# A change to a kernel

A Trainium2 kernel in raw Bass. Each change is traced through the code before it is run; then its result is given, and at the end why.

## The inputs

From the reference program:

~~~python
kernel_name = 'mk_metaformer_d2_conv_nhwc256_r4_c0e1d2'
~~~

The reference program's inputs, by name, type and shape:

~~~text
x: float32 [32, 16, 16, 64]
L0_conv_w1: float32 [3, 3, 64, 64]
L0_conv_b1: float32 [64]
L0_conv_w2: float32 [3, 3, 64, 64]
L0_conv_b2: float32 [64]
L0_ffn_router_w: float32 [8, 64]
L0_ffn_w1: float32 [8, 64, 64]
L0_ffn_b1: float32 [8, 64]
L0_ffn_w2: float32 [8, 64, 64]
L0_ffn_b2: float32 [8, 64]
L1_conv_Wd: float32 [8, 64, 64]
L1_conv_Wc: float32 [64, 512]
L1_conv_bc: float32 [64]
L1_ffn_Wr: float32 [64, 8]
L1_ffn_br: float32 [8]
L1_ffn_W1: float32 [8, 64, 64]
L1_ffn_b1: float32 [8, 64]
L1_ffn_g1: float32 [8, 64]
L1_ffn_be1: float32 [8, 64]
L1_ffn_m1: float32 [8, 64]
L1_ffn_v1: float32 [8, 64]
L1_ffn_W2: float32 [8, 64, 64]
L1_ffn_b2: float32 [8, 64]
L1_ffn_g2: float32 [8, 64]
L1_ffn_be2: float32 [8, 64]
L1_ffn_m2: float32 [8, 64]
L1_ffn_v2: float32 [8, 64]
L1_ffn_Wo: float32 [8, 64, 64]
L1_ffn_bo: float32 [8, 64]
~~~

## The kernel

This version passes the check below. Parts that the changes do not touch are left out, as marked.

~~~python
from contextlib import ExitStack
import concourse.bass as bass
from concourse import mybir
ALU = mybir.AluOpType
ACT = mybir.ActivationFunctionType
AX = mybir.AxisListType
F32 = mybir.dt.float32
F32R = mybir.dt.float32r
P = 128
B, H, W, C = 32, 16, 16, 64
E = 8
T = 4
NP = B // 2
KP = E // 2
CH = P * T
NB = NP // 2
T2 = 2 * T
NG = 4
GP = NP // NG
M = H * W
PADH, PADW = H + 2, W + 2
EPS_C, EPS_T, EPS_BN = 1e-6, 1e-5, 1e-3
ROUNDS = 3
DIRECTIONS = [(0, -1), (1, -1), (1, 0), (1, 1), (0, 1), (-1, 1), (-1, 0), (-1, -1)]
VECS = ["L1_ffn_b1", "L1_ffn_g1", "L1_ffn_be1", "L1_ffn_m1", "L1_ffn_v1",
        "L1_ffn_b2", "L1_ffn_g2", "L1_ffn_be2", "L1_ffn_m2", "L1_ffn_v2"]
ROW = {name: KP * n for n, name in enumerate(VECS)}
ROW_GB1 = KP * len(VECS)
ROW_GB2 = ROW_GB1 + 1
ROW_BC = ROW_GB1 + 2
ROW_ROUTER = ROW_GB1 + 4
ROW_B1 = ROW_ROUTER + E
NROWS = ROW_B1 + E
def wait(eng, sem, value):
    if isinstance(value, int) and value <= 0:
        return
    eng.wait_ge(sem, value)
def rep(ap, axis, n):
    shape = list(ap.shape)
    shape[axis] = n
    return ap.broadcast_to(shape)
def metaformer_kernel(nc, a, out):
    ctx = ExitStack()
    with ctx:
        def sb(name, shape, dt=F32):
            return ctx.enter_context(nc.sbuf_tensor(name, shape, dt))
        sems = {}
        def sem(name):
            sems[name] = ctx.enter_context(nc.semaphore(name))
            return sems[name]
        pair = [ctx.enter_context(nc.psum_tensor(f"pair{i}", [P, 2, 512], F32)) for i in range(4)]
# ... lines 52 to 126 left out
        cw = sb("cw", [P, T2 * E])
        cT = sb("cT", [T2 * E, 2, P])
        c_dram = nc.dram_tensor("c_dram", [NB, 2, E, CH], F32)
        xp = sb("xp", [P, 2, PADH, 2, PADW])
        cvs = sb("cvs", [P, 2, 2, 2, P])
        ln_sum = sb("ln_sum", [P, 2, 2, T2])
        ln_var = sb("ln_var", [P, 2, 2, T2])
        ln_rstd = sb("ln_rstd", [P, 2, 2, T2])
        ln_c = sb("ln_c", [P, 2, 2, T2, C])
        ln_x = sb("ln_x", [P, 2, 2, T2, C])
        xT_flat = xT[:, :, :, :].rearrange("p g c n -> p (g c n)")
        ln_sq = [xT_flat[:, T2 * (C + 1) * st:T2 * (C + 1) * (st + 1)].rearrange("p (t c) -> p t c", c=C + 1) for st in range(2)]
        fsum = sb("fsum", [P, T2, C])
        feat = xT_flat[:, 10 * P:12 * P].rearrange("p (j n) -> p j n", n=C)
        featT = xT_flat[0:C, 12 * P:16 * P]
        fl = sb("fl", [P, 4, T, E])
        fm = sb("fm", [P, 4, T])
        whl = sb("whl", [P, T, 2, E], F32R)
        wT = sb("wT", [2 * E, T * P], F32R)
        wspread = ln_x[:, :, :, :, :].rearrange("p s v t c -> p (s v) (t c)").rearrange("p k (u t n) -> p k u t n", u=2, t=T)
        b2sel = sb("b2sel", [P, KP, 2, E])
        u16 = sb("u16", [2 * E, C])
        ctab = sb("ctab", [P, T * C])
        S = sem
        x_in = [S(f"x_in{g}") for g in range(NG)]
        x_first = [S(f"x_first{half}") for half in range(2)]
        w_gate, w_moe, w_conv, w_ffn, w_vec = S("w_gate"), S("w_moe"), S("w_conv"), S("w_ffn"), S("w_vec")
        consts, consts_v, zeroed = S("consts"), S("consts_v"), S("zeroed")
        vecs_ready, cols_ready = S("vecs_ready"), S("cols_ready")
        neg_shift_dup = S("neg_shift_dup")
        w_hi, router_ready, f2_scaled, b2_sel = (S(n) for n in ("w_hi", "router_ready", "f2_scaled", "b2_sel"))
        own_zero = S("own_zero")
        bn_step, bn_pow, s2_spread = S("bn_step"), S("bn_pow"), S("s2_spread")
        conv_wT, conv_wTs, conv_v, conv_vs = S("conv_wT"), S("conv_wTs"), S("conv_v"), S("conv_vs")
        tok_slot_stats = S("tok_slot_stats")
        tok_mean_var = S("tok_mean_var")
        tok_quarter_var = S("tok_quarter_var")
        tok_half_std = S("tok_half_std")
        tok_inv_std = S("tok_inv_std")
        tok_var_over = S("tok_var_over")
        tok_twice_std = S("tok_twice_std")
        tok_rstd_ready = S("tok_rstd_ready")
        tok_bias_ready = S("tok_bias_ready")
        tok_share_1 = S("tok_share_1")
        tok_share = S("tok_share")
        tok_normed_scalar = S("tok_normed_scalar")
        tok_centred_pool = S("tok_centred_pool")
        tok_normed_pool = S("tok_normed_pool")
        rows_T = S("rows_T")
        rows_T_copied = S("rows_T_copied")
        trace_done = S("trace_done")
        trace_ready = S("trace_ready")
        rtrace_ready = S("rtrace_ready")
        trace_scaled = S("trace_scaled")
        root_trace = S("root_trace")
        gram_done = S("gram_done")
        A_ready = S("A_ready")
        ones_set = S("ones_set")
        ns_square = [S(f"ns_square{g}") for g in range(NG)]
        ns_q = [S(f"ns_q{g}") for g in range(NG)]
        ns_cube = [S(f"ns_cube{g}") for g in range(NG)]
        ns_p = [S(f"ns_p{g}") for g in range(NG)]
        third_vec = S("third_vec")
        third_applied = S("third_applied")
        fourth_vec = S("fourth_vec")
        y_terms = S("y_terms")
        y_ready = S("y_ready")
        conv1_done = S("conv1_done")
        conv1_relu = S("conv1_relu")
        conv2_done = S("conv2_done")
        conv2_tanh = S("conv2_tanh")
        gate_rows_ready = S("gate_rows_ready")
        gate_in_psum = S("gate_in_psum")
        gate_ready = S("gate_ready")
        first_x1 = S("first_x1")
        gated = S("gated")
        x1_ready = S("x1_ready")
        moe_slot_stats = S("moe_slot_stats")
        moe_mean_var = S("moe_mean_var")
        moe_var_eps = S("moe_var_eps")
        moe_rstd_ready = S("moe_rstd_ready")
        moe_centred = S("moe_centred")
        moe_normed = S("moe_normed")
        moe_residual = S("moe_residual")
        tok_T = S("tok_T")
        tok_T_copied = S("tok_T_copied")
        logits_done = S("logits_done")
        route_step = S("route_step")
        route_tanh = S("route_tanh")
        c_T = S("c_T")
        bias_in = S("bias_in")
        c_copied = S("c_copied")
        c_written = S("c_written")
        c_spread = [S(f"c_spread{k}") for k in range(KP)]
        hidden_done = S("hidden_done")
        hidden_gelu = S("hidden_gelu")
        hidden_scaled = S("hidden_scaled")
        second_done = S("second_done")
        moe_y_copied = S("moe_y_copied")
        moe_y_back = S("moe_y_back")
        moe_added = S("moe_added")
        ln_summed = [S(f"ln_summed{st}") for st in range(2)]
        ln_centred = [S(f"ln_centred{st}") for st in range(2)]
        ln_squared = [S(f"ln_squared{st}") for st in range(2)]
        ln_var_ready = [S(f"ln_var_ready{st}") for st in range(2)]
        ln_rstd_ready = [S(f"ln_rstd_ready{st}") for st in range(2)]
        ln_normed = [S(f"ln_normed{st}") for st in range(2)]
        ln_last_normed, ln_eps = S("ln_last_normed"), S("ln_eps")
        mix_T = S("mix_T")
        mix_padded = S("mix_padded")
        conv_done = S("conv_done")
        conv_copied = S("conv_copied")
        mix_back_done = S("mix_back_done")
        mix_added = S("mix_added")
        ffn_T = S("ffn_T")
        ffn_T_copied = S("ffn_T_copied")
        batch_sum = S("batch_sum")
        rt_tensor = S("rt_tensor")
        rt_logits = S("rt_logits")
        rt_vector = S("rt_vector")
        rt_scalar = S("rt_scalar")
        rt_exp_table = S("rt_exp_table")
        rt_spread = S("rt_spread")
        rt_copied_vector = S("rt_copied_vector")
        rt_copied_scalar = S("rt_copied_scalar")
        const_added = S("const_added")
        layer1_done = S("layer1_done")
        layer1_relu = S("layer1_relu")
        layer2_done = S("layer2_done")
        layer2_scaled = S("layer2_scaled")
        layer3_done = S("layer3_done")
        ffn_y_copied = S("ffn_y_copied")
        ffn_y_back = S("ffn_y_back")
        ffn_added = S("ffn_added")
        stored = S("stored")
        x_dram = a["x"].rearrange("b h w c -> (b h w c)").rearrange("(i p n) -> p i n", p=P, n=T * C)
        o_dram = out.rearrange("b h w c -> (b h w c)").rearrange("(i p n) -> p i n", p=P, n=T * C)
        def blk(t, b):
            return t[:, bass.ds(2 * b, 2), :].rearrange("p i (t c) -> p (i t) c", c=C)
        COL_TRACE, COL_THIRD, COL_FOURTH, COL_C1, COL_C2 = 272, 288, 292, 296, 300
        SCALAR_SLOTS = 10
        THIRD = [2.25 ** k / 3.0 for k in range(ROUNDS + 2)]
        def halves(j):
            return slice(C * j, C * (j + 1))
        def group(g):
            return slice(GP * g, GP * (g + 1))
        def state(g, n):
            return bank[g][:, 0:GP * (C + 1)].rearrange("p (i c) -> p i c", c=C + 1)[:, :, 0:n]
        block = ctx.enter_context(nc.Block())
        @block.sync
        def _(sp):
            for half in range(2):
                first = slice(GP // 2 * half, GP // 2 * (half + 1))
                sp.dma_start(x[:, first, :], x_dram[:, first, :]).then_inc(x_first[half], 16)
            for g in range(1, NG):
                sp.dma_start(x[:, GP * g:GP * (g + 1), :], x_dram[:, GP * g:GP * (g + 1), :]).then_inc(x_in[g], 16)
            sp.wait_ge(zeroed, 2)
            for name in VECS:
                sp.dma_start(vec_rows[ROW[name]:ROW[name] + KP, :],
                             a[name].rearrange("(k two) h -> k (two h)", two=2)).then_inc(w_vec, 16)
            for half in range(2):
                s = slice(C * half, C * (half + 1))
                sp.dma_start(vec_rows[ROW_GB1:ROW_GB1 + 1, s], a["L0_conv_b1"].rearrange("(a c) -> a c", a=1)).then_inc(w_vec, 16)
                sp.dma_start(vec_rows[ROW_GB2:ROW_GB2 + 1, s], a["L0_conv_b2"].rearrange("(a c) -> a c", a=1)).then_inc(w_vec, 16)
                sp.dma_start(vec_rows[ROW_ROUTER:ROW_B1, s], a["L0_ffn_router_w"]).then_inc(w_vec, 16)
                sp.dma_start(vec_rows[ROW_B1:NROWS, s], a["L0_ffn_b1"]).then_inc(w_vec, 16)
                sp.dma_start(vec_rows[ROW_BC:ROW_BC + 1, s], a["L1_conv_bc"].rearrange("(a c) -> a c", a=1)).then_inc(w_vec, 16)
            for half in range(2):
                s = slice(C * half, C * (half + 1))
                sp.dma_start(wd[s, :, :], a["L1_conv_Wd"].rearrange("(k two) c e -> two c k e", two=2)[half]).then_inc(w_conv, 16)
            sp.dma_start(wc[:, :, :], a["L1_conv_Wc"].rearrange("o (d e) -> o d e", d=8)).then_inc(w_conv, 16)
            for half in range(2):
                s = slice(C * half, C * (half + 1))
                sp.dma_start(gw1[s, :], a["L0_conv_w1"][1, 1]).then_inc(w_gate, 16)
                sp.dma_start(gw2[s, :], a["L0_conv_w2"][1, 1]).then_inc(w_gate, 16)
            for half in range(2):
                s = slice(C * half, C * (half + 1))
                sp.dma_start(w1f[s, :].rearrange("p (e h) -> p e h", e=E), a["L0_ffn_w1"].rearrange("e c h -> c e h")).then_inc(w_moe, 16)
                sp.dma_start(w2[s, :, :], a["L0_ffn_w2"].rearrange("e h c -> h e c")).then_inc(w_moe, 16)
            for th in range(2):
                for it in range(T):
                    first = T * E * th + it
                    sp.dma_start(b2m[first:first + T * (E - 1) + 1:T, T * th + it, :], a["L0_ffn_b2"]).then_inc(w_moe, 16)
            for half in range(2):
                s = slice(C * half, C * (half + 1))
                sp.dma_start(f1f[s, :].rearrange("p (e h) -> p e h", e=E), a["L1_ffn_W1"].rearrange("e c h -> c e h")).then_inc(w_ffn, 16)
                sp.dma_start(f2[s, :, :], a["L1_ffn_W2"].rearrange("(k two) h o -> two h k o", two=2)[half]).then_inc(w_ffn, 16)
                sp.dma_start(fo[s, :, :], a["L1_ffn_Wo"].rearrange("(k two) h c -> two h k c", two=2)[half]).then_inc(w_ffn, 16)
                sp.dma_start(fo2[s, :, :], a["L1_ffn_Wo"].rearrange("e h c -> h e c")).then_inc(w_ffn, 16)
            for part in range(2):
                sp.dma_start(bo[E * part:E * (part + 1), :], a["L1_ffn_bo"]).then_inc(w_ffn, 16)
            sp.dma_start(wr[:, :], a["L1_ffn_Wr"]).then_inc(w_ffn, 16)
            sp.dma_start(br[:, :], rep(a["L1_ffn_br"].rearrange("(a e) -> a e", a=1), 0, P)).then_inc(w_ffn, 16)
            for b in range(NB):
                sp.wait_ge(c_copied, b + 1)
                sp.dma_start(c_dram.ap()[b].rearrange("h e (r n) -> (h e r) n", r=T), cT[:, b % 2, :]).then_inc(c_written, 16)
                sp.wait_ge(c_written, 16 * (b + 1))
                for k in range(KP):
                    wait(sp, hidden_scaled, KP * (b - 2) + k + 1)
                    wait(sp, c_spread[k], 32 * b)
                    for th in range(2):
                        sp.dma_start(spread[b % 2][halves(th), 2 * k:2 * k + 2, :, :].rearrange("p e i n -> p (e i n)"),
                                     rep(c_dram.ap()[b, th, 2 * k:2 * k + 2].rearrange("(a e) n -> a (e n)", a=1), 0, C)).then_inc(c_spread[k], 16)
            for b in range(NB):
                sp.wait_ge(ffn_added, b + 1)
                sp.dma_start(o_dram[:, 2 * b:2 * b + 2, :], x[:, 2 * b:2 * b + 2, :]).then_inc(stored, 16)
            sp.wait_ge(stored, 16 * NB)
        R_U16, R_FEAT, R_FEATT, R_LOG, R_MAX, R_SUB, R_SUM, R_REC, R_W, R_WH, R_WL, R_CTAB = range(1, 13)
        W_GATE, W_VEC, W_MOE, W_CONV, W_FFN = 64, 16 * (len(VECS) + 10), 16 * 12, 48, 16 * 12
        def pair_of(product, n):
            if product == "layer1":
                at = 2 * n - 1 + max(0, (n - 3) // 4) if n else 0
            elif product == "layer2":
                at = 2 * n + 2 + max(0, (n - 2) // 4)
            else:
                at = 9 * n + 13
            return pair[(3, 1, 0)[at % 3]]
        @block.gpsimd
        def _(pool):
            g = nc.gpsimd
            g.memset(neg_half[:, :], -0.5).then_inc(consts, 1)
            g.memset(pos_half[:, :], 0.5).then_inc(consts, 1)
            g.memset(vec_rows[:, :], 0.0).then_inc(zeroed, 1)
            g.memset(b2m[:, :, :], 0.0).then_inc(zeroed, 1)
            g.memset(ident[:, :], 0.0).then_inc(consts, 1)
            g.memset(half_ident[:, :], 0.0).then_inc(consts, 1)
            g.memset(half_mean[:, :], 0.0).then_inc(consts, 1)
            g.memset(sel_f[:, :, :], 0.0).then_inc(consts, 1)
            g.memset(same_img[:, :], 0.0).then_inc(consts, 1)
            for e in range(E):
                g.memset(rank[:, :].rearrange("p (h e r) -> p h e r", h=2, e=E)[:, :, e, :], float(E - e)).then_inc(consts, 1)
            pool.wait_ge(consts, 15)
            g.memset(same_img[0:C, 0:C], 1.0).then_inc(consts, 1)
            pool.wait_ge(consts, 16)
            g.memset(same_img[C:P, C:P], 1.0).then_inc(consts, 1)
            pool.wait_ge(consts, 17)
            def fill(tile, value, base, pattern):
                return g.affine_select(out=tile, in_=tile, compare_op=ALU.not_equal, fill=value, base=base,
                                       pattern=pattern, channel_multiplier=1)
            fill(ident[:, :], 1.0, 0, [[-1, P]]).then_inc(consts, 1)
            n = 18
            for tile, value, step in ((half_ident, 0.5, (0, -C)), (half_mean, 1.0 / B, (0, -C, C))):
                for base in step:
                    pool.wait_ge(consts, n)
                    fill(tile[:, :], value, base, [[-1, tile.shape[1]]]).then_inc(consts, 1)
                    n += 1
            for base in (0, -E):
                pool.wait_ge(consts, n)
                fill(sel_f[:, :, :].rearrange("p k (u h) -> p k u h", u=2), 1.0, base, [[-2, KP], [-1, 2], [0, C]]).then_inc(consts, 1)
                n += 1
            pool.wait_ge(zeroed, 2)
            def tok_norm_pool(gr):
                slots = slice(SCALAR_SLOTS, 16)
                rows = x[:, group(gr), :].rearrange("p i (t c) -> p (i t) c", c=C)[:, slots, :]
                normed = xn[:, group(gr), :].rearrange("p i (t c) -> p (i t) c", c=C)[:, slots, :]
                over = lambda col: rep(col.rearrange("p (n o) -> p n o", o=1), 2, C)
                pool.wait_ge(tok_mean_var, gr + 1)
                g.tensor_tensor(normed, rows, over(mv2[:, gr % 2, slots, 0]), ALU.subtract).then_inc(tok_centred_pool, 1)
                pool.wait_ge(tok_centred_pool, gr + 1)
                pool.wait_ge(tok_rstd_ready, gr + 1)
                g.tensor_tensor(normed, normed, over(tok_rstd[:, gr % 2, slots]), ALU.mult).then_inc(tok_normed_pool, 1)
            def root_of_trace(gr):
                pool.wait_ge(trace_scaled, gr + 1)
                g.tensor_tensor(root[:, group(gr)], trm[:, group(gr)], pos_half[:, 0:GP], ALU.pow).then_inc(root_trace, 1)
            tok_norm_pool(0)
            tok_norm_pool(1)
            root_of_trace(0)
            tok_norm_pool(2)
            root_of_trace(1)
            tok_norm_pool(3)
            g.memset(xp[:, :, :, :, :], 0.0).then_inc(consts_v, 1)
            g.memset(router[:, :, :], 0.0).then_inc(consts_v, 1)
            g.memset(fsum[:, :, :], 0.0).then_inc(consts_v, 1)
            pool.wait_ge(consts_v, 3)
            root_of_trace(2)
            root_of_trace(3)
            pool.wait_ge(cols_ready, 1)
            col = lambda name: cols[:, ROW[name]:ROW[name] + KP]
            for i, n in enumerate("12"):
                g.tensor_scalar(bn_t[:, 2 * i, :], col("L1_ffn_v" + n), EPS_BN, None, ALU.add).then_inc(bn_step, 1)
            for i in range(2):
                pool.wait_ge(bn_step, i + 1)
                g.tensor_tensor(bn_t[:, 2 * i + 1, :], bn_t[:, 2 * i, :], neg_half[:, 0:KP], ALU.pow).then_inc(bn_pow, 1)
            for i, (n, bn) in enumerate((("1", bn1), ("2", bn2))):
                pool.wait_ge(bn_pow, i + 1)
                k = 2 + 4 * i
                g.tensor_tensor(bn[:, 0, :], bn_t[:, 2 * i + 1, :], col("L1_ffn_g" + n), ALU.mult).then_inc(bn_step, 1)
                g.tensor_tensor(bn_t[:, 2 * i, :], col("L1_ffn_b" + n), col("L1_ffn_m" + n), ALU.subtract).then_inc(bn_step, 1)
                pool.wait_ge(bn_step, k + 2)
# ... lines 416 to 438 left out
            def moe_sub(b):
                if b >= NB:
                    return
                pool.wait_ge(moe_normed, b)
                g.tensor_tensor(xc[:, :, :], blk(x, b), rep(mv[:, 0:T2, 0].rearrange("p (n o) -> p n o", o=1), 2, C),
                                ALU.subtract).then_inc(moe_centred, 1)
# ... lines 445 to 453 left out
            def moe_resid(b):
                if b >= NB:
                    return
                pool.wait_ge(moe_normed, b + 1)
                xb = blk(x, b).rearrange("p (i t) c -> p t i c", i=2)
                g.tensor_tensor(xb, xb, xnb[:, b % 2].rearrange("p (t i) c -> p t i c", i=2), ALU.add).then_inc(moe_residual, 1)
# ... lines 460 to 480 left out
            def ln_scale(st, b):
                pool.wait_ge(ln_var_ready[st], b + 1)
                wait(pool, ln_normed[st], b - 1)
                g.tensor_tensor(ln_rstd[:, st, b % 2, :], ln_var[:, st, b % 2, :], neg_half[:, 0:T2], ALU.pow).then_inc(ln_rstd_ready[st], 1)
# ... lines 485 to 510 left out
        def _(dve):
            v = nc.vector
            def over(col, n, c=C):
                return rep(col.rearrange("p (n o) -> p n o", o=1), 2, c)
# ... lines 515 to 569 left out
            def normal(gr):
                dve.wait_ge(rtrace_ready, gr + 1)
                dve.wait_ge(gram_done, gr + 1)
                v.tensor_tensor(Pm[:, group(gr), 0:C], state(gr, C), over(rtrace[:, group(gr)], GP), ALU.mult).then_inc(A_ready, 1)
            def take_q(gr, k):
                n = C + 1 if k % 2 else C
                dve.wait_ge(ns_square[gr], k + 1)
                v.scalar_tensor_tensor(out=Qm[:, group(gr), 0:n], in0=state(gr, n), scalar=-THIRD[k], in1=Pm[:, group(gr), 0:n],
                                       op0=ALU.mult, op1=ALU.add).then_inc(ns_q[gr], 1)
                if k == 0:
                    v.tensor_copy(Qm[:, group(gr), C:C + 1], state(gr, C + 1)[:, :, C:C + 1]).then_inc(ns_q[gr], 1)
            def take_p(gr, k):
                n = C if k % 2 else C + 1
                dve.wait_ge(ns_cube[gr], k + 1)
                v.scalar_tensor_tensor(out=Pm[:, group(gr), 0:n], in0=state(gr, n), scalar=-THIRD[k], in1=Qm[:, group(gr), 0:n],
                                       op0=ALU.mult, op1=ALU.add).then_inc(ns_p[gr], 1)
            def apply_third(gr):
                gs = group(gr)
                dve.wait_ge(third_vec, gr + 1)
                v.scalar_tensor_tensor(out=cvec[:, gs], in0=bank[gr][:, COL_THIRD:COL_THIRD + GP], scalar=-THIRD[ROUNDS], in1=Qm[:, gs, C],
                                       op0=ALU.mult, op1=ALU.add).then_inc(third_applied, 1)
# ... lines 591 to 598 left out
            def gate_rows(gr):
                gs = group(gr)
                dve.wait_ge(conv2_tanh, gr + 1)
                v.scalar_tensor_tensor(out=gspread[:, gs, :], in0=over(g2[:, gs], GP), scalar=1.0,
                                       in1=rep(half_ident[:, :].rearrange("p (o c) -> p o c", o=1), 1, GP),
                                       op0=ALU.add, op1=ALU.mult).then_inc(gate_rows_ready, 1)
            def moe_stat(b, t):
                if b >= NB:
                    return
                if t == 0:
                    wait(dve, x1_ready, b)
                    wait(dve, moe_mean_var, b)
                v.bn_stats(stats[:, t, :], blk(x, b)[:, t, :]).then_inc(moe_slot_stats, 1)
            def moe_aggr(b):
                dve.wait_ge(moe_slot_stats, T2 * (b + 1))
                wait(dve, moe_var_eps, b)
                wait(dve, moe_centred, b)
                for t in range(T2):
                    last = v.bn_aggr(mv[:, t, :], stats[:, t, :])
                last.then_inc(moe_mean_var, 1)
            def moe_stats(b):
                for t in range(T2):
                    moe_stat(b, t)
                moe_aggr(b)
            def moe_sub(b):
                dve.wait_ge(moe_mean_var, b + 1)
                wait(dve, moe_normed, b)
                v.tensor_tensor(xc[:, :, :], blk(x, b), over(mv[:, 0:T2, 0], T2), ALU.subtract).then_inc(moe_centred, 1)
# ... lines 627 to 634 left out
            ROUTE = 16
            def route(b, part, ahead=NB):
                base = ROUTE * b
                lg = bank[7][:, 0:T2 * E]
                mx = lambda i: m12[:, i, :]
                by_e = lambda flat: flat.rearrange("p (h e r) -> p h r e", h=2, e=E)
                bc = lambda col: rep(col.rearrange("p (h r o) -> p h r o", h=2, o=1), 3, E)
                TT = v.tensor_tensor
                def step(n, after):
                    dve.wait_ge(route_step, base + after)
                if part == 0:
                    dve.wait_ge(logits_done, b + 1)
                    v.tensor_reduce(mx(0), by_e(lg), AX.X, ALU.max).then_inc(route_step, 1)
                    moe_stat(ahead, 0)
                    step(2, 1)
                    TT(by_e(raw1), by_e(lg), bc(mx(0)), ALU.is_equal).then_inc(route_step, 1)
                    moe_stat(ahead, 1)
                    step(3, 2)
                    TT(raw1, raw1, rank[:, :], ALU.mult).then_inc(route_step, 1)
                    moe_stat(ahead, 2)
                    step(4, 3)
                    v.tensor_reduce(mx(2), by_e(raw1), AX.X, ALU.max).then_inc(route_step, 1)
                    moe_stat(ahead, 3)
                    step(5, 4)
                    TT(by_e(one1[:, :]), by_e(raw1), bc(mx(2)), ALU.is_equal).then_inc(route_step, 1)
                    moe_stat(ahead, 4)
                    step(6, 5)
                    v.scalar_tensor_tensor(out=tmp, in0=one1[:, :], scalar=-3.0e38, in1=lg, op0=ALU.mult, op1=ALU.add).then_inc(route_step, 1)
                    moe_stat(ahead, 5)
                    step(7, 6)
                    v.tensor_reduce(mx(1), by_e(tmp), AX.X, ALU.max).then_inc(route_step, 1)
                    step(8, 7)
                    wait(dve, route_tanh, b)
                    TT(mx(4), mx(1), mx(0), ALU.subtract).then_inc(route_step, 1)
                    TT(by_e(one2), by_e(tmp), bc(mx(1)), ALU.is_equal).then_inc(route_step, 1)
                if part == 1:
                    step(10, 9)
                    TT(one2, one2, rank[:, :], ALU.mult).then_inc(route_step, 1)
                    moe_stat(ahead, 6)
                    step(11, 10)
                    v.tensor_reduce(mx(3), by_e(one2), AX.X, ALU.max).then_inc(route_step, 1)
                    moe_stat(ahead, 7)
                    step(12, 11)
                    TT(by_e(one2), by_e(one2), bc(mx(3)), ALU.is_equal).then_inc(route_step, 1)
                    step(13, 12)
                    TT(diff, one2, one1[:, :], ALU.subtract).then_inc(route_step, 1)
                    TT(both[:, :], one1[:, :], one2, ALU.add).then_inc(route_step, 1)
                if part == 2:
                    dve.wait_ge(route_tanh, b + 1)
                    step(15, 14)
                    TT(by_e(diff), by_e(diff), bc(mx(5)), ALU.mult).then_inc(route_step, 1)
                    step(16, 15)
                    wait(dve, c_T, b)
                    TT(cw[:, :], diff, both[:, :], ALU.add).then_inc(route_step, 1)
            def moe_add(b):
                dve.wait_ge(moe_y_back, b + 1)
                dve.wait_ge(moe_residual, b + 1)
                xb = x[:, 2 * b:2 * b + 2, :].rearrange("p i n -> p (i n)")
                v.tensor_tensor(xb, xb, bank[7 if b == NB - 1 else 6], ALU.add).then_inc(moe_added, 1)
            def moe_scale(b, k):
                N = KP * b + k
                dve.wait_ge(c_spread[k], 32 * (b + 1))
                dve.wait_ge(hidden_gelu, 2 * N + 2)
                wait(dve, second_done, N - 1)
                v.tensor_tensor(scaled[:, N % 2].rearrange("p u i n -> p i u n"),
                                pair[N % 2][:, :, :].rearrange("p i (u n) -> p i u n", u=2),
                                spread[b % 2][:, 2 * k:2 * k + 2, :, :].rearrange("p u i n -> p i u n"), ALU.mult).then_inc(hidden_scaled, 1)
            def ln_start(st, b):
                if st:
                    dve.wait_ge(mix_added, b + 1)
                else:
                    dve.wait_ge(moe_added, b + 1)
                v.tensor_reduce(ln_sum[:, st, b % 2, :], blk(x, b), AX.X, ALU.add).then_inc(ln_summed[st], 1)
                dve.wait_ge(ln_summed[st], b + 1)
                wait(dve, ln_squared[st], b - 1)
                wait(dve, ln_normed[st], b - 1)
                v.scalar_tensor_tensor(out=ln_c[:, st, b % 2], in0=over(ln_sum[:, st, b % 2, :], T2), scalar=-1.0 / C, in1=blk(x, b),
                                       op0=ALU.mult, op1=ALU.add).then_inc(ln_centred[st], 1)
            def ln_vars(st, b):
                dve.wait_ge(ln_squared[st], b + 1)
                dve.wait_ge(ln_eps, st + 1)
                wait(dve, ln_rstd_ready[st], b - 1)
                v.tensor_reduce(ln_var[:, st, b % 2, :], ln_sq[st], AX.X, ALU.add).then_inc(ln_var_ready[st], 1)
            def ln_mult(st, b):
                dve.wait_ge(ln_rstd_ready[st], b + 1)
                wait(dve, ffn_T if st else mix_T, b - 1)
                xc_ = ln_c[:, st, b % 2].rearrange("p (i t) c -> p t i c", i=2)
                rs_ = rep(ln_rstd[:, st, b % 2, :].rearrange("p (i t o) -> p t i o", i=2, o=1), 3, C)
                v.tensor_tensor(ln_x[:, st, b % 2].rearrange("p (t i) c -> p t i c", i=2), xc_, rs_,
                                ALU.mult).then_inc(ln_last_normed if st else ln_normed[0], 1)
            def mix_add(b):
                dve.wait_ge(mix_back_done, b + 1)
                xb = x[:, 2 * b:2 * b + 2, :].rearrange("p i n -> p (i n)")
                v.tensor_tensor(xb, xb, bank[7], ALU.add).then_inc(mix_added, 1)
            def scale_f2():
                dve.wait_ge(s2_spread, 1)
                dve.wait_ge(w_ffn, W_FFN)
                for j in range(2):
                    s2 = bank[6][halves(j), :].rearrange("p (k n) -> p k n", n=P)[:, :, halves(j)]
                    v.tensor_tensor(f2[halves(j), :, :], f2[halves(j), :, :], s2, ALU.mult).then_inc(f2_scaled, 1)
            def x1_gated(b):
                dve.wait_ge(gate_ready, 1)
                gx = blk(xn, 0).rearrange("p (i t) c -> p i t c", t=T)
                gb = rep(gate[:, 0:2, :].rearrange("p i (o c) -> p i o c", o=1), 2, T)
                v.tensor_tensor(gx, gx, gb, ALU.mult).then_inc(first_x1, 1)
            def x1_added(b):
                dve.wait_ge(first_x1, 1)
                v.tensor_tensor(blk(x, 0), blk(x, 0), blk(xn, 0), ALU.add).then_inc(first_x1, 1)
                dve.wait_ge(first_x1, 2)
            tok_stats(0, 0, 16)
            tok_aggr(0)
            tok_stats(1, 0, 6)
            tok_chain(0, 6)
            tok_stats(1, 11, 16)
            tok_aggr(1)
            tok_stats(2, 0, 6)
            tok_chain(1, 6)
            tok_stats(2, 11, 16)
            traces(0)
            tok_aggr(2)
            dve.wait_ge(ones_set, 1)
            normal(0)
            tok_stats(3, 0, 6)
            tok_chain(2, 6)
            take_q(0, 0)
            tok_stats(3, 11, 16)
            tok_aggr(3)
            traces(1)
            take_p(0, 0)
            normal(1)
            tok_chain(3)
            take_q(0, 1)
            take_q(1, 0)
            take_p(0, 1)
            take_p(1, 0)
            take_q(0, 2)
            take_q(1, 1)
            traces(2)
            take_p(0, 2)
            take_p(1, 1)
            normal(2)
            take_q(0, 3)
            take_q(1, 2)
            apply_third(0)
            take_p(1, 2)
            apply_fourth(0)
            take_q(1, 3)
            traces(3)
            apply_third(1)
            normal(3)
            apply_fourth(1)
            gate_rows(0)
            take_q(2, 0)
            gate_rows(1)
            take_q(3, 0)
            take_p(2, 0)
            x1_gated(0)
            take_p(3, 0)
            take_q(2, 1)
            x1_added(0)
            take_q(3, 1)
            take_p(2, 1)
            take_p(3, 1)
            scale_f2()
            moe_stats(0)
            take_q(2, 2)
            take_q(3, 2)
            moe_sub(0)
            take_p(2, 2)
            take_p(3, 2)
            take_q(2, 3)
            take_q(3, 3)
            apply_third(2)
            apply_third(3)
            apply_fourth(2)
            apply_fourth(3)
            moe_mult(0)
            gate_rows(2)
            gate_rows(3)
            moe_stats(1)
            moe_sub(1)
            moe_mult(1)
            dve.wait_ge(bn_step, 11)
            dve.wait_ge(own_zero, 1)
            for half in range(2):
                flat = b2sel[halves(half), :, :, :].rearrange("p k s e -> p (k s e)")
                step = 2 * E + 2
                for part in range(2):
                    first = E * part + half
                    v.tensor_copy(flat[:, first:first + (KP - 1) * step + 1:step], bn2[halves(half), 1, :]).then_inc(b2_sel, 1)
            for half in range(2):
                for two in range(2):
                    v.tensor_copy(neg_shift2[halves(half), :, two], bn2[halves(two), 2, :]).then_inc(neg_shift_dup, 1)
            for part in range(3):
                route(0, part)
            moe_stats(2)
            for part in range(2):
                route(1, part)
            moe_stats(3)
            for b in range(NB - 1):
                if b == 0:
                    route(1, 2)
                moe_scale(b, 0)
                if b:
                    route(b + 1, 2)
                moe_scale(b, 1)
                if b == NB - 2:
                    ln_start(0, 0)
                moe_scale(b, 2)
                if b:
                    moe_add(b - 1)
                if b + 2 < NB:
                    route(b + 2, 0, b + 4)
                moe_scale(b, 3)
                if b + 2 < NB:
                    route(b + 2, 1, b + 4)
                if b + 4 < NB:
                    moe_aggr(b + 4)
            b = NB - 1
            moe_scale(b, 0)
            ln_vars(0, 0)
            moe_scale(b, 1)
            ln_start(0, 1)
            ln_mult(0, 0)
            moe_scale(b, 2)
            moe_add(b - 1)
            ln_vars(0, 1)
            moe_scale(b, 3)
            ln_start(0, 2)
            ln_mult(0, 1)
            moe_add(b)
            ln_vars(0, 2)
            for b in range(NB + 1):
                if b + 3 < NB:
                    ln_start(0, b + 3)
                if b + 2 < NB:
                    ln_mult(0, b + 2)
                if 1 <= b <= NB:
                    mix_add(b - 1)
                    ln_start(1, b - 1)
                if b + 3 < NB:
                    ln_vars(0, b + 3)
                if 1 <= b <= NB:
                    ln_vars(1, b - 1)
            ln_mult(1, NB - 1)
            def rstep(n, ins):
                ins.then_inc(rt_vector, 1)
            dve.wait_ge(rt_tensor, 1)
            rstep(R_U16, v.tensor_tensor(u16[:, :], bank[4][0:2 * E, 0:C], bo[:, :], ALU.add))
            dve.wait_ge(rt_tensor, 2)
            rstep(R_FEAT, v.tensor_copy(feat[:, :, :].rearrange("p t c -> p (t c)"), bank[0][:, 0:T * C]))
            dve.wait_ge(rt_tensor, 3)
            rstep(R_FEATT, v.tensor_copy(featT[:, :], bank[1][0:C, :]))
            dve.wait_ge(rt_logits, 1)
            brb = rep(br[:, :].rearrange("p (o e) -> p o e", o=1), 1, T)
            rstep(R_LOG, v.tensor_tensor(fl[:, 0], bank[0][:, 0:T * E].rearrange("p (t e) -> p t e", t=T), brb, ALU.add))
            dve.wait_ge(rt_vector, R_LOG)
            rstep(R_MAX, v.tensor_reduce(fm[:, 0, :], fl[:, 0], AX.X, ALU.max))
            dve.wait_ge(rt_vector, R_MAX)
            rstep(R_SUB, v.tensor_tensor(fl[:, 1], fl[:, 0], over(fm[:, 0, :], T, E), ALU.subtract))
            dve.wait_ge(rt_scalar, 1)
            rstep(R_SUM, v.tensor_reduce(fm[:, 1, :], fl[:, 2], AX.X, ALU.add))
            dve.wait_ge(rt_vector, R_SUM)
            rstep(R_REC, v.reciprocal(fm[:, 2, :], fm[:, 1, :]))
            dve.wait_ge(rt_vector, R_REC)
            rstep(R_W, v.tensor_tensor(fl[:, 3], fl[:, 2], over(fm[:, 2, :], T, E), ALU.mult))
            dve.wait_ge(rt_vector, R_W)
            rstep(R_WH, v.tensor_copy(whl[:, :, 0, :], fl[:, 3]))
            dve.wait_ge(rt_vector, R_WH)
            rstep(R_WL, v.tensor_tensor(whl[:, :, 1, :], fl[:, 3], whl[:, :, 0, :].bitcast(F32), ALU.subtract))
            def spread_in(k):
                dve.wait_ge(rt_spread, k + 1)
                v.tensor_copy(wspread[:, k].rearrange("p u t n -> p (u t n)"), bank[4][:, :]).then_inc(rt_copied_vector, 1)
            def ffn_scale(n):
                k = n % KP
                dve.wait_ge(layer2_done, n + 1)
                wait(dve, layer3_done, n - 1)
                if k % 2:
                    dve.wait_ge(rt_copied_scalar, k // 2 + 1)
                else:
                    dve.wait_ge(rt_copied_vector, k // 2 + 1)
                for u in range(2):
                    h = pair_of("layer2", n)[:, u, :].rearrange("p (j n) -> p j n", j=2)
                    w = rep(wspread[:, k, u].rearrange("p (o t) n -> p o (t n)", o=1), 1, 2)
                    v.scalar_tensor_tensor(out=hid2[:, n % 2, u, :].rearrange("p (j n) -> p j n", j=2), in0=h,
                                           scalar=neg_shift2[:, k, u:u + 1], in1=w, op0=ALU.max, op1=ALU.mult).then_inc(layer2_scaled, 1)
            def ffn_add(b):
                dve.wait_ge(ffn_y_back, b + 1)
                dve.wait_ge(const_added, b + 1)
                xb = x[:, 2 * b:2 * b + 2, :].rearrange("p i n -> p (i n)")
                v.tensor_tensor(xb, xb, pair_of("back", b)[:, 0, :], ALU.add).then_inc(ffn_added, 1)
            spread_in(0)
            dve.wait_ge(neg_shift_dup, 4)
            ffn_scale(0)
            spread_in(2)
            dve.wait_ge(rt_tensor, 5)
            rstep(R_CTAB, v.tensor_copy(ctab[:, :], bank[4][:, 0:T * C]))
            for n in range(1, KP * NB):
                ffn_scale(n)
                if n > KP and n % KP == 1:
                    ffn_add(n // KP - 1)
            ffn_add(NB - 1)
        @block.scalar
        def _(act_e):
            s = nc.scalar
            def half_std_of(gr):
                act_e.wait_ge(tok_quarter_var, gr + 1)
                wait(act_e, tok_twice_std, gr - 1)
                s.activation(half_std[:, gr % 2, :], quarter_var[:, gr % 2, :], ACT.Sqrt).then_inc(tok_half_std, 1)
            def tok_norm(gr):
                act_e.wait_ge(tok_bias_ready, gr + 1)
                xg = x[:, group(gr), :].rearrange("p i (t c) -> p (i t) c", c=C)
                ng = xn[:, group(gr), :].rearrange("p i (t c) -> p (i t) c", c=C)
                for t in range(SCALAR_SLOTS):
                    last = s.activation(ng[:, t, :], xg[:, t, :], ACT.Identity, scale=tok_rstd[:, gr % 2, t:t + 1],
                                        bias=tok_bias[:, gr % 2, t:t + 1])
                last.then_inc(tok_normed_scalar, 1)
            def rows_copy(gr):
                wait(act_e, gram_done, gr - 1)
                for c in range(2):
                    act_e.wait_ge(rows_T, 2 * gr + c + 1)
                    s.activation(xT[:, gr % 2, c, :], bank[4 + c][:, :], ACT.Copy).then_inc(rows_T_copied, 1)
            def gate_relu(gr):
                act_e.wait_ge(conv1_done, gr + 1)
                act_e.wait_ge(cols_ready, 1)
                s.activation(g1[:, group(gr)], bank[gr][:, COL_C1:COL_C1 + GP], ACT.Relu, bias=cols[:, ROW_GB1:ROW_GB1 + 1]).then_inc(conv1_relu, 1)
            def gate_tanh(gr):
                act_e.wait_ge(conv2_done, gr + 1)
                act_e.wait_ge(cols_ready, 2)
                s.activation(g2[:, group(gr)], bank[gr][:, COL_C2:COL_C2 + GP], ACT.Tanh, scale=0.5, bias=half_gb2[:, 0:1]).then_inc(conv2_tanh, 1)
            def gate_out(gr):
                act_e.wait_ge(gate_in_psum, gr + 1)
                s.activation(gate[:, group(gr), :].rearrange("p i c -> p (i c)"), bank[4 + gr % 2][:, 0:GP * C], ACT.Copy).then_inc(gate_ready, 1)
            half_std_of(0)
            tok_norm(0)
            half_std_of(1)
            rows_copy(0)
            tok_norm(1)
            half_std_of(2)
            rows_copy(1)
            act_e.wait_ge(vecs_ready, 1)
            s.activation(cols[:, :], bank[7][:, 0:NROWS], ACT.Copy).then_inc(cols_ready, 1)
            act_e.wait_ge(cols_ready, 1)
            s.activation(half_gb2[:, :], cols[:, ROW_GB2:ROW_GB2 + 1], ACT.Copy, scale=0.5).then_inc(cols_ready, 1)
            tok_norm(2)
            half_std_of(3)
            act_e.wait_ge(conv_wT, 1)
            s.activation(wdT[:, :, 0, :], bank[6][0:C, :].rearrange("p (d c) -> p d c", d=8), ACT.Copy).then_inc(conv_wTs, 1)
            rows_copy(2)
            tok_norm(3)
            s.activation(wdT[:, :, 1, :], bank[6][0:C, :].rearrange("p (d c) -> p d c", d=8), ACT.Copy).then_inc(conv_wTs, 1)
            rows_copy(3)
            act_e.wait_ge(conv_wT, 2)
            s.activation(wcT[:, :, :].rearrange("p d c -> p (d c)"), bank[7][0:C, :], ACT.Copy).then_inc(conv_wTs, 1)
            act_e.wait_ge(consts_v, 2)
            for i in range(2):
                s.activation(router[halves(i), i, :], cols[halves(i), ROW_ROUTER:ROW_B1], ACT.Copy).then_inc(router_ready, 1)
            act_e.wait_ge(consts, 24)
            s.activation(sel[:, :, :], sel_f[:, :, :], ACT.Copy).then_inc(w_hi, 1)
            gate_relu(0)
            gate_tanh(0)
            gate_relu(1)
            gate_tanh(1)
            gate_out(0)
            gate_out(1)
            act_e.wait_ge(conv_v, 1)
            s.activation(vconv[:, :, :], bank[7][:, :].rearrange("p (d o) -> p d o", d=8), ACT.Copy).then_inc(conv_vs, 1)
            def evac_x(b):
                act_e.wait_ge(tok_T, b + 1)
                wait(act_e, hidden_done, KP * (b - 2))
                s.activation(xs[:, b % 3, :], bank[6], ACT.Copy).then_inc(tok_T_copied, 1)
            def tanh(b):
                act_e.wait_ge(route_step, 16 * b + 8)
                wait(act_e, route_step, 16 * (b - 1) + 15)
                s.activation(m12[:, 5, :], m12[:, 4, :], ACT.Tanh, scale=0.5).then_inc(route_tanh, 1)
            def c_copy(b):
                act_e.wait_ge(c_T, b + 1)
                wait(act_e, c_written, 16 * (b - 1))
                wait(act_e, second_done, KP * (b - 2) + 1)
                s.activation(cT[:, b % 2, :], bank[7][0:T2 * E, P:2 * P], ACT.Copy, scale=0.5).then_inc(c_copied, 1)
            def evac_y(b):
                act_e.wait_ge(second_done, KP * (b + 1))
                wait(act_e, moe_y_back, b)
                s.activation(yTs[:, :].rearrange("p (h n) -> p h n", h=2), pair[2][:, :, 0:2 * P], ACT.Copy).then_inc(moe_y_copied, 1)
            def gelu(b, k):
                N = KP * b + k
                act_e.wait_ge(hidden_done, N + 1)
                for u in range(2):
                    h = pair[N % 2][:, :, 2 * P * u:2 * P * (u + 1)]
                    e = ROW_B1 + 2 * k + u
                    s.activation(h, h, ACT.Gelu, bias=cols[:, e:e + 1]).then_inc(hidden_gelu, 1)
            def ln_square(st, b):
                act_e.wait_ge(ln_centred[st], b + 1)
                wait(act_e, ln_var_ready[st], b)
                s.activation(ln_sq[st][:, :, 0:C], ln_c[:, st, b % 2], ACT.Square, scale=0.125).then_inc(ln_squared[st], 1)
            def mix_pad(b):
                act_e.wait_ge(mix_T, b + 1)
                wait(act_e, conv_done, b - 1)
                src = bank[6][:, :].rearrange("p (t i r w) -> p i r w t", t=T, i=2, r=H)
                for j in range(2):
                    dst = xp[:, b % 2, 1:H + 1, j, 1:W + 1].rearrange("p r (w t) -> p r w t", t=T)
                    last = s.activation(dst, src[:, j], ACT.Copy)
                last.then_inc(mix_padded, 1)
            def mix_bias(b):
                act_e.wait_ge(conv_done, b + 1)
                wait(act_e, mix_back_done, b - 1)
                for i in range(2):
                    src = pair[2 * (b % 2)][:, i, 0:2 * P].rearrange("p (r j q u) -> p u j r q", r=H, j=2, u=2)
                    for u in range(2):
                        last = s.activation(cvs[:, b % 2, i, u, :].rearrange("p (j r q) -> p j r q", j=2, r=H), src[:, u], ACT.Identity,
                                            bias=cols[:, ROW_BC:ROW_BC + 1])
                last.then_inc(conv_copied, 1)
            def ffn_in(b):
                act_e.wait_ge(ffn_T, b + 1)
                s.activation(xs_ffn[:, b, :], bank[2 + b % 2][:, :], ACT.Copy).then_inc(ffn_T_copied, 1)
            evac_x(0)
            gate_relu(2)
            gate_relu(3)
            gate_tanh(2)
            gate_tanh(3)
            gate_out(2)
            gate_out(3)
            evac_x(1)
            tanh(0)
            c_copy(0)
            for b in range(NB):
                gelu(b, 0)
                if b == 0:
                    tanh(1)
                if b + 2 < NB:
                    evac_x(b + 2)
                if b == NB - 1:
                    ln_square(0, 0)
                gelu(b, 1)
                if b:
                    evac_y(b - 1)
                if b + 1 < NB:
                    c_copy(b + 1)
                gelu(b, 2)
                if b == NB - 1:
                    ln_square(0, 1)
                gelu(b, 3)
                if b + 2 < NB:
                    tanh(b + 2)
            act_e.wait_ge(consts_v, 1)
            mix_pad(0)
            evac_y(NB - 1)
            ln_square(0, 2)
            for b in range(NB + 3):
                if b + 1 < NB:
                    mix_pad(b + 1)
                if b + 3 < NB:
                    ln_square(0, b + 3)
                if b < NB:
                    mix_bias(b)
                if 1 <= b < NB + 1:
                    ln_square(1, b - 1)
                if b == NB - 1:
                    s.activation(fm[:, 3, :], neg_half[:, 0:T], ACT.Exp).then_inc(rt_exp_table, 1)
                if b >= 3:
                    ffn_in(b - 3)
            def first_relu(n):
                k = n % KP
                act_e.wait_ge(layer1_done, n + 1)
                wait(act_e, layer2_done, n - 1)
                s.activation(hid1[:, n % 2, :, :], pair_of("layer1", n)[:, :, :], ACT.Relu, scale=bn1[:, 0, k:k + 1],
                             bias=bn1[:, 1, k:k + 1]).then_inc(layer1_relu, 1)
            def evac_f(b):
                act_e.wait_ge(layer3_done, KP * (b + 1))
                wait(act_e, ffn_y_back, b)
                s.activation(yTf[:, :, :], pair[2][:, :, 0:2 * P], ACT.Copy).then_inc(ffn_y_copied, 1)
            act_e.wait_ge(bn_step, 11)
            first_relu(0)
# ... lines 1108 to 1121 left out
        def _(pe):
            t = nc.tensor
            def traces(gr):
                pe.wait_ge(tok_share, gr + 1)
                t.matmul(bank[gr][:, COL_TRACE:COL_TRACE + 16], same_img[:, :], share[:, gr % 2, :], start=True, stop=True).then_inc(trace_done, 1)
# ... lines 1127 to 1162 left out
            def third(gr):
                pe.wait_ge(ns_q[gr], ROUNDS + 2)
                for i in range(GP):
                    for j in range(2):
                        last = t.matmul(bank[gr][halves(j), COL_THIRD + i:COL_THIRD + i + 1], Pm[halves(j), GP * gr + i, 0:C],
                                        Qm[halves(j), GP * gr + i, C:C + 1], start=True, stop=True)
                last.then_inc(third_vec, 1)
# ... lines 1170 to 1176 left out
            def gate_conv1(gr):
                pe.wait_ge(y_ready, gr + 1)
                pe.wait_ge(w_gate, W_GATE)
                for j in range(2):
                    last = t.matmul(bank[gr][halves(j), COL_C1:COL_C1 + GP], gw1[halves(j), :], yv[halves(j), group(gr)], start=True, stop=True)
                last.then_inc(conv1_done, 1)
            def gate_conv2(gr):
                pe.wait_ge(conv1_relu, gr + 1)
                for j in range(2):
                    last = t.matmul(bank[gr][halves(j), COL_C2:COL_C2 + GP], gw2[halves(j), :], g1[halves(j), group(gr)], start=True, stop=True)
                last.then_inc(conv2_done, 1)
            def gate_spread(gr):
                pe.wait_ge(gate_rows_ready, gr + 1)
                wait(pe, gate_ready, gr - 1)
                pe.wait_ge(rows_T_copied, 2 * NG)
                t.matmul(bank[4 + gr % 2][:, 0:GP * C], same_img[:, :], gspread[:, group(gr), :].rearrange("p i c -> p (i c)"),
                         start=True, stop=True).then_inc(gate_in_psum, 1)
# ... lines 1194 to 1275 left out
            def moe_logits(b):
                pe.wait_ge(tok_T_copied, b + 1)
                wait(pe, c_copied, b)
                o = bank[7][:, 0:T2 * E].rearrange("p (h e i u) -> p h u i e", h=2, e=E, i=2)
                for j in range(T):
                    last = t.matmul(o[:, j // 2, j % 2], xs[:, b % 3, P * j:P * (j + 1)], router[:, :, :], start=True, stop=True)
                last.then_inc(logits_done, 1)
            def moe_c(b):
                pe.wait_ge(route_step, 16 * (b + 1))
                t.transpose(bank[7][0:T2 * E, P:2 * P], cw[:, :], ident[:, :]).then_inc(c_T, 1)
            def moe_first(b, k):
                N = KP * b + k
# ... lines 1288 to 1297 left out
            def moe_bias(b):
                wait(pe, moe_y_copied, b)
                pe.wait_ge(c_copied, b + 1)
                for th in (1, 0):
                    for u in range(2):
                        for i in range(2):
                            last = t.matmul(pair[2][halves(i), th, P * u:P * (u + 1)], b2m[:, 4 * th + 2 * i + u, :], cT[:, b % 2, :],
                                            start=(u == 0), stop=False)
                    if th:
                        last.then_inc(bias_in, 1)
            def moe_second(b, k):
                N = KP * b + k
# ... lines 1310 to 1320 left out
            def moe_back(b):
                pe.wait_ge(moe_y_copied, b + 1)
                wait(pe, tok_T_copied, min(b + 3, NB))
                if b == NB - 1:
                    pe.wait_ge(c_copied, NB)
                o = bank[7 if b == NB - 1 else 6].rearrange("p (i t c) -> p t i c", i=2, t=T)
                for j in range(T):
# ... lines 1328 to 1502 left out
            def weights_out(k):
                for u in range(2):
                    one = rep(sel[0:2 * E, k, C * u:C * u + 1], 1, P)
                    last = t.matmul(bank[4 + k % 2][:, 2 * P * u:2 * P * (u + 1)], one, wT[:, :].rearrange("p (t n) -> p t n", t=T)[:, :, 0:C],
                                    start=True, stop=True)
                last.then_inc(rt_spread, 1)
# ... lines 1509 to 1533 left out
_INS = ['x', 'L0_conv_w1', 'L0_conv_b1', 'L0_conv_w2', 'L0_conv_b2', 'L0_ffn_router_w', 'L0_ffn_w1', 'L0_ffn_b1',
# ... lines 1535 to 1537 left out
_OUTS = [((32, 16, 16, 64), 'float32')]
def kernel(**inputs):
# ... lines 1540 to 1545 left out
    for name in _INS:
        arr = _np.ascontiguousarray(inputs[name])
        arrays[f"in_{name}_dram"] = arr
        args[name] = nc.dram_tensor(f"in_{name}_dram", arr.shape, _mybir.dt.from_np(arr.dtype), kind="ExternalInput").ap()
    outs = []
    for i, (shape, dtype) in enumerate(_OUTS):
        dt = _mybir.dt.from_np(_np.dtype(dtype))
        outs.append(nc.dram_tensor(f"out_{i}_dram", shape, dt, kind="ExternalOutput").ap())
# ... lines 1554 to 1558 left out
~~~

## The check

Each version is built for the chip and then run in the instruction-level simulator with its race detector on. The run must end, and the outputs must be finite and agree with the reference within bounds. A version can fail by a data race, a semaphore race, a deadlock, NaN or inf, wrong values, a read of memory that it has not written, or a refusal by the build. The simulator fills memory that was never written with NaN and refuses most reads of bytes that still belong to an earlier tile.

## Change 1, to the kernel above

~~~diff
--- before.py
+++ after.py
@@ -318,8 +318,6 @@
             sp.dma_start(wr[:, :], a["L1_ffn_Wr"]).then_inc(w_ffn, 16)
             sp.dma_start(br[:, :], rep(a["L1_ffn_br"].rearrange("(a e) -> a e", a=1), 0, P)).then_inc(w_ffn, 16)
             for b in range(NB):
-                sp.wait_ge(c_copied, b + 1)
-                sp.dma_start(c_dram.ap()[b].rearrange("h e (r n) -> (h e r) n", r=T), cT[:, b % 2, :]).then_inc(c_written, 16)
                 sp.wait_ge(c_written, 16 * (b + 1))
                 for k in range(KP):
                     wait(sp, hidden_scaled, KP * (b - 2) + k + 1)
@@ -828,15 +826,11 @@
             for part in range(3):
                 route(0, part)
             moe_stats(2)
-            for part in range(2):
+            for part in range(3):
                 route(1, part)
             moe_stats(3)
             for b in range(NB - 1):
-                if b == 0:
-                    route(1, 2)
                 moe_scale(b, 0)
-                if b:
-                    route(b + 1, 2)
                 moe_scale(b, 1)
                 if b == NB - 2:
                     ln_start(0, 0)
@@ -848,6 +842,7 @@
                 moe_scale(b, 3)
                 if b + 2 < NB:
                     route(b + 2, 1, b + 4)
+                    route(b + 2, 2)
                 if b + 4 < NB:
                     moe_aggr(b + 4)
             b = NB - 1
@@ -1012,6 +1007,8 @@
                 wait(act_e, c_written, 16 * (b - 1))
                 wait(act_e, second_done, KP * (b - 2) + 1)
                 s.activation(cT[:, b % 2, :], bank[7][0:T2 * E, P:2 * P], ACT.Copy, scale=0.5).then_inc(c_copied, 1)
+                act_e.wait_ge(c_copied, b + 1)
+                act_e.dma_start(c_dram.ap()[b].rearrange("h e (r n) -> (h e r) n", r=T), cT[:, b % 2, :]).then_inc(c_written, 16)
             def evac_y(b):
                 act_e.wait_ge(second_done, KP * (b + 1))
                 wait(act_e, moe_y_back, b)
~~~

### Trace

1. The hunks, in order.
- Hunk 1, sync: drops `sp.wait_ge(c_copied, b + 1)` and the DMA `cT[:, b % 2]` to `c_dram[b]`; `c_written` wait stays.
- Hunk 2, vector: `route(1, 2)` moves before `moe_stats(3)`; the in-loop `route(1, 2)` and `route(b + 1, 2)` go. Touches `route_step`, `route_tanh`, `c_T`, `diff`, `both`, `cw`, `m12[:, 5]`.
- Hunk 3, vector: `route(b + 2, 2)` directly after `route(b + 2, 1, b + 4)`.
- Hunk 4, scalar: `c_copy` gains a wait on `c_copied` and the dropped DMA, incrementing `c_written` by 16.

2. Counts of `route_step`. Part 0 gives 9, part 1 gives 5, part 2 gives 2: 16 = `ROUTE`. NB = 8, so the loop runs b = 0..6 and part 2 runs for b + 2 = 2..7. Routes 0..7 each get all parts once, in order. Part 2's `step(15, 14)` covers the writes of `diff` and `both` just issued.

3. Does the prologue `route(1, 2)` get `route_tanh >= 2`? `tanh(1)` follows `gelu(0, 0)` on ScalarE and needs `route_step >= 24`, given by `route(1, 0)`. `gelu(0, 0)` needs `hidden_done >= 1`; `moe_first` is left out. The old `route(1, 2)` stood before `moe_scale(0, 0)`; only `moe_stats(3)` changes sides. Its outputs feed block 3, whose `evac_x(3)` comes in ScalarE trip 1, well after `tanh(1)`. `c_T >= 1` needs only route 0. On printed lines no cycle forms.

4. Does the loop's `route(b + 2, 2)` get `route_tanh >= b + 3`? `tanh(b + 2)` ends ScalarE trip b, after `gelu(b, 3)`. Trip 0: `tanh(2)` needs `route_step >= 40`, given by `route(2, 0)` before `moe_scale(0, 3)`. `moe_scale(0, 3)` already waits `hidden_gelu >= 8`, i.e. `gelu(0, 3)`, so `tanh(2)` is next on ScalarE and ready. Trip 3: 88 from `route(5, 0)`. Trip 5: `tanh(7)` needs 120. All are met.

5. `wait(dve, c_T, b)` for route b + 2 asks `c_T >= b + 2`, so `moe_c(b + 1)`. `c_copy(b + 1)` waits for that same count and stands before `gelu(b, 2)` on ScalarE, which `moe_scale(b, 2)` needs. The count is reached already, and the same wait orders the `cw` overwrite after the transpose's read. `moe_aggr(b + 4)` now follows part 2, whose waits are all satisfiable without it.

6. Bank 7: can `moe_c(b + 2)` now run earlier and collide? It waits `route_step >= 16(b + 3)`, after every read of `lg` by route b + 2. Against `c_copy(b + 1)`'s read: `moe_logits(b + 2)` waits `c_copied >= b + 2`, and route b + 2 waits `logits_done`; the chain orders it. `moe_logits(b + 3)` waits `c_copied >= b + 3`, after route b + 2 and `c_copy(b + 2)`. TensorE code is unchanged.

7. `m12[:, 5]`: `tanh(b)` waits `16(b - 1) + 15`, the read in part 2 of b - 1; part 2 waits `route_tanh`. Both directions hold.

8. The moved DMA. The Trainium skill, DMA: Bandwidth & Descriptors, states that a plain DMA from ACT is HWDGE; both sides are F32, no cast. Its read of `cT` follows `act_e.wait_ge(c_copied, b + 1)`, a completion signal of the Copy. Neighbours `gelu` touch other memory.

9. Several DMAs in flight on `c_written`? Formerly sync waited `16 * (b + 1)` before issuing the next. Now `c_copy(b)` itself waits only `16 * (b - 1)`: b = 1 waits nothing, b = 2 waits 16. The same page warns that a shared semaphore can be filled by a later DMA. Is DMA b issued only after DMA b - 1 completes? Order on ScalarE: `c_copy(0)`, `gelu(0, 0)`, `tanh(1)`, `evac_x(2)`, `gelu(0, 1)`, `c_copy(1)`. `c_copy(1)` needs `c_T >= 2`, from `route(1, 2)`.

10. In the old order `route(1, 2)` also preceded `moe_scale(0, 0)`, so `c_T >= 2` carries no `c_spread` knowledge. `gelu(0, 0)` and `gelu(0, 1)` write `pair[0]`, `pair[1]` first time; a wait on `hidden_scaled` for N = 0, 1 has no earlier scale to need. `evac_x(2)` waits `tok_T >= 3`, from statistics done before the loop. No printed line orders DMA 1 after DMA 0's completion or after `sp.wait_ge(c_written, 16)`. That wait can be met by mixed increments, and sync then reads `c_dram[0]`. For b = 2, `route(2, 2)` follows `moe_scale(0, 3)`, which waited `c_spread`, hence `c_written >= 16`; DMA 2 against the wait for 32 is closed by `evac_y(0)` and `gelu(1, 1)` only through left-out lines.

11. Weighing. Steps 3 to 8 show no deadlock or refusal. The first fault is DMAs 0 and 1 sharing `c_written` unordered with sync's wait for 16. An unseen TensorE order could close it, and a data race on `c_dram[0]` is the second reading. The forecast is a semaphore race.

Verdict before the run: it fails with a semaphore race (chance of passing: 24 in 100).

### Result

The version failed with a semaphore race.

~~~text
SemaphoreRace: Activation (I-2081) increments semaphore 199:c_written from 16 to 32 and is not ordered after SP (I-110)'s wait for it >= 16, which can be met by Activation (I-2066) (incremented it to 16) and also by this update: on hardware the wait may pass after either.
~~~

## Trying a fix

Steps 9 to 11 found this fault. I-2066 and I-2081 are ScalarE's DMAs 0 and 1; I-110 is sync's wait for 16 on 199:c_written. `c_copy(b)` must wait for `16 * b`, ordering each later increment after those counted; all trips are covered.

~~~diff
--- before.py
+++ after.py
@@ -1005,5 +1005,5 @@
             def c_copy(b):
                 act_e.wait_ge(c_T, b + 1)
-                wait(act_e, c_written, 16 * (b - 1))
+                wait(act_e, c_written, 16 * b)
                 wait(act_e, second_done, KP * (b - 2) + 1)
                 s.activation(cT[:, b % 2, :], bank[7][0:T2 * E, P:2 * P], ACT.Copy, scale=0.5).then_inc(c_copied, 1)
~~~

DMA b is now issued only after DMA b - 1 has landed, so its increment follows every increment that sync's wait for `16 * b` counts. The stronger wait also still protects `cT[:, b % 2]` from DMA b - 2. It needs only a DMA issued earlier on ScalarE, so it adds no cycle. What remains is a hidden fault around the earlier `route(b + 2, 2)`, where the TensorE order is left out; steps 4 to 7 make that unlikely. Chance of passing: 88 in 100.

The patched version passed the check.

The run confirms that with `16 * b` no increment can stand in for an earlier DMA's: the patch cures the fault in the simulator, though the patched version was not run on a chip. It gives up any overlap of successive `c_dram` DMAs. Since the wait stands before the Copy, it also holds that back, which the fault did not require: successive blocks use different halves of `cT`. No run tested the `route` hunks alone.

## Why change 1 failed

Before the change, sync ran `sp.wait_ge(c_written, 16 * (b + 1))` before issuing the next such DMA, which kept one in flight. The Trainium skill, DMA: Bandwidth & Descriptors, gives the rule: completion is not FIFO per issuing engine, and a later DMA's increments can fill a shared count. On hardware the result can be wrong: sync may spread `c_dram[0]` before it has landed (not run).

The trace in hindsight. One remark in step 10 is false as written: `gelu(0, 0)` and `gelu(0, 1)` do not write `pair[0]` and `pair[1]` for the first time, since `gelu` works in place on `h` after `hidden_done`. They are only the first two trips of N, with no earlier `moe_scale` to wait for, and that part holds. Steps 9 and 10 decided it. The result settles step 11's doubt: no unseen TensorE order closes that gap.

Steps 3 and 10 rested on left-out lines (`moe_first`, the producer of `tok_T`). Step 10's remark that `evac_y(0)` and `gelu(1, 1)` close DMA 2 against the wait for 32 was a guess; the printed wait `second_done >= 4` concerns block 0, and the message does not reach that pair. The patched version orders that pair as well. It leaves the moved `route` calls alone, so its pass bears out steps 2 to 7 in the simulator.

To carry over. When a DMA moves to another issuing engine, check whether the wait that kept one transfer in flight on its semaphore moved with it, evaluating the remaining wait on each trip; on the first trips it may be zero. An increment that a wait did not count is safe when it is ordered after that wait or after the increments that the wait counted. So restore that wait on the new engine, order the later DMA after the other engine's wait or, as the Trainium skill, DMA: Bandwidth & Descriptors, asks, give each in-flight slot its own semaphore.
